# Final phase: prefetch of the saved x1 groups on the sync queue, with one load semaphore per buffer half

A Trainium2 kernel in raw Bass, reviewed for correctness before it was run.

## The reference

~~~python
import numpy as np
import jax
import jax.numpy as jnp
def _softmax(x, axis=-1):
    return jax.nn.softmax(x, axis=axis)
def _gelu(x):
    return jax.nn.gelu(x, approximate=True)
def _silu(x):
    return jax.nn.silu(x)
def _sigmoid(x):
    return jax.nn.sigmoid(x)
def _layernorm(x, axis=-1, eps=1e-05):
    m = jnp.mean(x, axis=axis, keepdims=True)
    v = jnp.var(x, axis=axis, keepdims=True)
    return (x - m) / jnp.sqrt(v + eps)
def _scatter_add(tgt, idx, src, axis=0):
    return tgt.at[idx].add(src)
def _segment_sum(src, seg, n):
    return jax.ops.segment_sum(src, seg, n)
kernel_name = 'mk_decoder_postln_d1_seqx_r4_cb35d7'
def setup_inputs(seed: int=0):
    np.random.seed(seed)
    _w = jnp.asarray
    def _rec_inputs():
        import jax
        import jax.numpy as jnp
        _rk = jax.random.key(seed)
        x = -9.806e-05 + 1 * jax.random.normal(jax.random.fold_in(_rk, 1), (4, 1024, 256), jnp.float32)
        _lenS = 1024 - jax.random.randint(jax.random.fold_in(_rk, 7), (4,), 0, max(1, 1024 // 4) + 1, jnp.int32)
        _lenS2 = 64 - jax.random.randint(jax.random.fold_in(_rk, 8), (4,), 0, max(1, 64 // 4) + 1, jnp.int32)
        _ctx_1024P = jax.random.normal(jax.random.fold_in(_rk, 11), (4, 16, 256), jnp.float32)
        _ctx_1024c = jax.random.dirichlet(jax.random.fold_in(_rk, 511), 0.3 * jnp.ones((16,), jnp.float32), (4, 64))
        _ctx_1024t = jnp.einsum('bsk,bkd->bsd', _ctx_1024c, _ctx_1024P)
        _ctx_1024t = _ctx_1024t * jax.lax.rsqrt(jnp.mean(jnp.square(_ctx_1024t)) + 1e-12) * 0.953939
        ctx_1024 = -1.52775e-05 + 0.999936 * (_ctx_1024t + 0.3 * jax.random.normal(jax.random.fold_in(_rk, 611), (4, 64, 256), jnp.float32))
        return (x, ctx_1024)
    x, ctx_1024 = _rec_inputs()
    def _L0_attn_setup():
        import jax, jax.numpy as jnp
        import numpy as np
        LN_EPS = 1e-05
        def _forward(x, W_in, conv_w, conv_b, a_param, W_out, ln_w, ln_b):
            B, T, D = x.shape
            K = conv_w.shape[-1]
            proj = jnp.einsum('btd,ed->bte', x, W_in)
            gate, val = (proj[..., :D], proj[..., D:])
            g = jax.nn.sigmoid(gate)
            v = jax.lax.conv_general_dilated(val.transpose(0, 2, 1), conv_w, window_strides=(1,), padding=[(K // 2, K // 2)], feature_group_count=D, dimension_numbers=('NCH', 'OIH', 'NCH'))
            v = (v + conv_b[None, :, None]).transpose(0, 2, 1)
            a = jnp.tanh(a_param)
            gv = g * v
            def step(h, u):
                h = a * h + u
                return (h, h)
            h0 = jnp.zeros((B, D), dtype=x.dtype)
            _, y = jax.lax.scan(step, h0, gv.transpose(1, 0, 2))
            y = y.transpose(1, 0, 2)
            res = x + jnp.einsum('btd,ed->bte', y, W_out)
            mu = jnp.mean(res, axis=-1, keepdims=True)
            var = jnp.mean(jnp.square(res - mu), axis=-1, keepdims=True)
            return (res - mu) * jax.lax.rsqrt(var + LN_EPS) * ln_w + ln_b
        key = jax.random.key(seed)
        ks = jax.random.split(key, 6)
        B, T, D, K = (8, 512, 256, 5)
        x = jax.random.normal(ks[0], (B, T, D), dtype=jnp.float32)
        W_in = jax.random.normal(ks[1], (2 * D, D), dtype=jnp.float32) * (1.0 / np.sqrt(D))
        conv_w = jax.random.normal(ks[2], (D, 1, K), dtype=jnp.float32) * (1.0 / np.sqrt(K))
        conv_b = jax.random.normal(ks[3], (D,), dtype=jnp.float32) * 0.1
        a_param = jax.random.normal(ks[4], (D,), dtype=jnp.float32)
        W_out = jax.random.normal(ks[5], (D, D), dtype=jnp.float32) * (1.0 / np.sqrt(D))
        ln_w = jnp.ones((D,), dtype=jnp.float32)
        ln_b = jnp.zeros((D,), dtype=jnp.float32)
        return {'x': x, 'W_in': W_in, 'conv_w': conv_w, 'conv_b': conv_b, 'a_param': a_param, 'W_out': W_out, 'ln_w': ln_w, 'ln_b': ln_b}
    _L0_attn_all = _L0_attn_setup()
    _L0_attn_in = {k: v for k, v in _L0_attn_all.items() if k in ('W_in', 'conv_w', 'conv_b', 'a_param', 'W_out', 'ln_w', 'ln_b')}
    del _L0_attn_all
    def _L0_xattn_setup():
        import jax, jax.numpy as jnp
        import numpy as np
        D = 256
        NUM_ITERS = 3
        EPS = 1e-06
        SCALE = D ** (-0.5)
        def rmsnorm(x, w, eps=EPS):
            return x * jax.lax.rsqrt(jnp.mean(x * x, axis=-1, keepdims=True) + eps) * w
        def gru_cell(x, h, wih, whh, bih, bhh):
            gx = x @ wih.T + bih
            gh = h @ whh.T + bhh
            xr, xz, xn = jnp.split(gx, 3, axis=-1)
            hr, hz, hn = jnp.split(gh, 3, axis=-1)
            r = jax.nn.sigmoid(xr + hr)
            z = jax.nn.sigmoid(xz + hz)
            n = jnp.tanh(xn + r * hn)
            return (1.0 - z) * n + z * h
        key = jax.random.key(seed)
        ks = jax.random.split(key, 8)
        B, K, M, d = (8, 64, 1024, D)
        w_std = d ** (-0.5)
        return {'slots': jax.random.normal(ks[0], (B, K, d), jnp.float32), 'P': jax.random.normal(ks[1], (B, M, d), jnp.float32), 'Wq': jax.random.normal(ks[2], (d, d), jnp.float32) * w_std, 'Wk': jax.random.normal(ks[3], (d, d), jnp.float32) * w_std, 'Wv': jax.random.normal(ks[4], (d, d), jnp.float32) * w_std, 'gru_wih': jax.random.normal(ks[5], (3 * d, d), jnp.float32) * w_std, 'gru_whh': jax.random.normal(ks[6], (3 * d, d), jnp.float32) * w_std, 'gru_bih': jnp.zeros((3 * d,), jnp.float32), 'gru_bhh': jnp.zeros((3 * d,), jnp.float32), 'slot_norm_w': jnp.ones((d,), jnp.float32), 'input_norm_w': jnp.ones((d,), jnp.float32)}
    _L0_xattn_all = _L0_xattn_setup()
    _L0_xattn_in = {k: v for k, v in _L0_xattn_all.items() if k in ('Wq', 'Wk', 'Wv', 'gru_wih', 'gru_whh', 'gru_bih', 'gru_bhh', 'slot_norm_w', 'input_norm_w')}
    del _L0_xattn_all
    def _L0_ffn_setup():
        import jax, jax.numpy as jnp
        import numpy as np
        B, S, H, E = (2, 2048, 256, 8)
        SCALE = 0.5
        key = jax.random.key(seed)
        k1, k2 = jax.random.split(key)
        x = jax.random.normal(k1, (B, S, H), dtype=jnp.float32)
        gate_w = jax.random.normal(k2, (E, H), dtype=jnp.float32) * 0.02
        coeff = SCALE * (1.0 + 0.05 * jnp.arange(E, dtype=jnp.float32))
        expert_w = coeff[:, None, None] * jnp.eye(H, dtype=jnp.float32)
        return {'x': x, 'gate_w': gate_w, 'expert_w': expert_w}
    _L0_ffn_all = _L0_ffn_setup()
    _L0_ffn_in = {k: v for k, v in _L0_ffn_all.items() if k in ('gate_w', 'expert_w')}
    del _L0_ffn_all
    return {'x': x, 'ctx_1024': ctx_1024, 'L0_attn_W_in': _L0_attn_in['W_in'], 'L0_attn_conv_w': _L0_attn_in['conv_w'], 'L0_attn_conv_b': _L0_attn_in['conv_b'], 'L0_attn_a_param': _L0_attn_in['a_param'], 'L0_attn_W_out': _L0_attn_in['W_out'], 'L0_attn_ln_w': _L0_attn_in['ln_w'], 'L0_attn_ln_b': _L0_attn_in['ln_b'], 'L0_xattn_Wq': _L0_xattn_in['Wq'], 'L0_xattn_Wk': _L0_xattn_in['Wk'], 'L0_xattn_Wv': _L0_xattn_in['Wv'], 'L0_xattn_gru_wih': _L0_xattn_in['gru_wih'], 'L0_xattn_gru_whh': _L0_xattn_in['gru_whh'], 'L0_xattn_gru_bih': _L0_xattn_in['gru_bih'], 'L0_xattn_gru_bhh': _L0_xattn_in['gru_bhh'], 'L0_xattn_slot_norm_w': _L0_xattn_in['slot_norm_w'], 'L0_xattn_input_norm_w': _L0_xattn_in['input_norm_w'], 'L0_ffn_gate_w': _L0_ffn_in['gate_w'], 'L0_ffn_expert_w': _L0_ffn_in['expert_w']}
def reference(x, ctx_1024, L0_attn_W_in, L0_attn_conv_w, L0_attn_conv_b, L0_attn_a_param, L0_attn_W_out, L0_attn_ln_w, L0_attn_ln_b, L0_xattn_Wq, L0_xattn_Wk, L0_xattn_Wv, L0_xattn_gru_wih, L0_xattn_gru_whh, L0_xattn_gru_bih, L0_xattn_gru_bhh, L0_xattn_slot_norm_w, L0_xattn_input_norm_w, L0_ffn_gate_w, L0_ffn_expert_w):
    import jax
    import jax.numpy as jnp
    def _L0_attn_ref(x, W_in, conv_w, conv_b, a_param, W_out, ln_w, ln_b):
        import jax, jax.numpy as jnp
        import numpy as np
        LN_EPS = 1e-05
        def _forward(x, W_in, conv_w, conv_b, a_param, W_out, ln_w, ln_b):
            B, T, D = x.shape
            K = conv_w.shape[-1]
            proj = jnp.einsum('btd,ed->bte', x, W_in)
            gate, val = (proj[..., :D], proj[..., D:])
            g = jax.nn.sigmoid(gate)
            v = jax.lax.conv_general_dilated(val.transpose(0, 2, 1), conv_w, window_strides=(1,), padding=[(K // 2, K // 2)], feature_group_count=D, dimension_numbers=('NCH', 'OIH', 'NCH'))
            v = (v + conv_b[None, :, None]).transpose(0, 2, 1)
            a = jnp.tanh(a_param)
            gv = g * v
            def step(h, u):
                h = a * h + u
                return (h, h)
            h0 = jnp.zeros((B, D), dtype=x.dtype)
            _, y = jax.lax.scan(step, h0, gv.transpose(1, 0, 2))
            y = y.transpose(1, 0, 2)
            res = x + jnp.einsum('btd,ed->bte', y, W_out)
            mu = jnp.mean(res, axis=-1, keepdims=True)
            var = jnp.mean(jnp.square(res - mu), axis=-1, keepdims=True)
            return (res - mu) * jax.lax.rsqrt(var + LN_EPS) * ln_w + ln_b
        return _forward(x, W_in, conv_w, conv_b, a_param, W_out, ln_w, ln_b)
    def _L0_xattn_ref(slots, P, Wq, Wk, Wv, gru_wih, gru_whh, gru_bih, gru_bhh, slot_norm_w, input_norm_w):
        import jax, jax.numpy as jnp
        import numpy as np
        D = 256
        NUM_ITERS = 3
        EPS = 1e-06
        SCALE = D ** (-0.5)
        def rmsnorm(x, w, eps=EPS):
            return x * jax.lax.rsqrt(jnp.mean(x * x, axis=-1, keepdims=True) + eps) * w
        def gru_cell(x, h, wih, whh, bih, bhh):
            gx = x @ wih.T + bih
            gh = h @ whh.T + bhh
            xr, xz, xn = jnp.split(gx, 3, axis=-1)
            hr, hz, hn = jnp.split(gh, 3, axis=-1)
            r = jax.nn.sigmoid(xr + hr)
            z = jax.nn.sigmoid(xz + hz)
            n = jnp.tanh(xn + r * hn)
            return (1.0 - z) * n + z * h
        Pn = rmsnorm(P, input_norm_w)
        k_proj = Pn @ Wk.T
        v_proj = Pn @ Wv.T
        for _ in range(NUM_ITERS):
            sn = rmsnorm(slots, slot_norm_w)
            q_proj = sn @ Wq.T
            scores = jnp.einsum('bkd,bmd->bkm', q_proj, k_proj) * SCALE
            attn = jax.nn.softmax(scores, axis=-2)
            attn = attn / (jnp.sum(attn, axis=-1, keepdims=True) + EPS)
            updates = jnp.einsum('bkm,bmd->bkd', attn, v_proj)
            slots = gru_cell(updates, slots, gru_wih, gru_whh, gru_bih, gru_bhh)
        return slots
    def _L0_ffn_ref(x, gate_w, expert_w):
        import jax, jax.numpy as jnp
        import numpy as np
        B, S, H, E = (2, 2048, 256, 8)
        SCALE = 0.5
        scores = jnp.einsum('bsh,eh->bse', x, gate_w)
        chosen = jnp.argmax(scores, axis=-1)
        onehot = jax.nn.one_hot(chosen, gate_w.shape[0], dtype=x.dtype)
        expert_out = jnp.einsum('bsh,efh->bsef', x, expert_w)
        return x + jnp.einsum('bsef,bse->bsf', expert_out, onehot)
    x = _layernorm(x + _L0_attn_ref(x, L0_attn_W_in, L0_attn_conv_w, L0_attn_conv_b, L0_attn_a_param, L0_attn_W_out, L0_attn_ln_w, L0_attn_ln_b), axis=-1)
    x = _layernorm(x + _L0_xattn_ref(x, ctx_1024, L0_xattn_Wq, L0_xattn_Wk, L0_xattn_Wv, L0_xattn_gru_wih, L0_xattn_gru_whh, L0_xattn_gru_bih, L0_xattn_gru_bhh, L0_xattn_slot_norm_w, L0_xattn_input_norm_w), axis=-1)
    x = _layernorm(x + _L0_ffn_ref(x, L0_ffn_gate_w, L0_ffn_expert_w), axis=-1)
    return x
_drawn_inputs = setup_inputs
def setup_inputs(seed=0):
    import zlib
    import numpy as np
    out = dict(_drawn_inputs(seed))
    spreads = {'L0_attn_ln_w': (1.0, 0.2),
     'L0_attn_ln_b': (0.0, 0.1),
     'L0_xattn_gru_bih': (0.0, 0.1),
     'L0_xattn_gru_bhh': (0.0, 0.1),
     'L0_xattn_slot_norm_w': (1.0, 0.6),
     'L0_xattn_input_norm_w': (1.0, 0.2)}
    factors = {'L0_ffn_gate_w': 8.0}
    for name, (base, spread) in spreads.items():
        noise = np.random.default_rng([zlib.crc32(name.encode()), seed]).standard_normal(out[name].shape)
        drawn = base * np.exp(spread * noise) if base else spread * noise
        out[name] = jnp.asarray(drawn.astype(out[name].dtype))
    for name, factor in factors.items():
        out[name] = (out[name] * factor).astype(out[name].dtype)
    return out
~~~

## The kernel before

This version passed the check below.

Parts that the change does not touch are left out, as marked.

~~~python
from contextlib import ExitStack
import concourse.bass as bass
from concourse import mybir
ALU = mybir.AluOpType
ACT = mybir.ActivationFunctionType
F32 = mybir.dt.float32
F32R = mybir.dt.float32r
I32 = mybir.dt.int32
AX_X = mybir.AxisListType.X
P = 128
BANK = 512
EPS_LN = 1e-5
EPS_RMS = 1e-6
EPS_ATTN = 1e-6
B = 4
ITERS = 3
RSQRT_SEED = 0x5F3759DF
PASSES = ((0, 0), (1, 0), (0, 1))
def decoder_layer(nc, x, xT, ctxT, vecs, w_inT, w_outT, wq, wkT, wvT, wihT, whhT, gateT, expertT,
                  lnw, lnb, ident_in, order_in, out, x1_dram):
    TOK, D = x.shape
    M = ctxT.shape[1] // B
    T = TOK // B
    C = D // P
    J = T // BANK
    TJ = BANK // P
    NT = T // P
    G3 = wihT.shape[1]
    E = gateT.shape[1]
    K = 5
    HALO = K // 2
    V_CB, V_A, V_SN, V_IN, V_BIH, V_BHH = K, K + 1, K + 2, K + 3, K + 4, K + 7
    NV = K + 10
    STEPS = ITERS * B
    U = J * C
    SCALE = float(D) ** -0.5
    assert C == 2 and J == 2 and TJ == 4 and 2 * M == P and vecs.shape[2] == NV
    x_v = x.rearrange("(b t p) d -> p b t d", b=B, p=P)
    x1_v = x1_dram.rearrange("(b t p) d -> p b t d", b=B, p=P)
    out_v = out.rearrange("(b t p) d -> p b t d", b=B, p=P)
    xT_v = xT.rearrange("(c p) (b t) -> p c b t", p=P, b=B)
# ... lines 42 to 44 left out
    with root:
        def space(stack):
            def sb(name, shape, dt=F32):
                return stack.enter_context(nc.sbuf_tensor(name, shape, dt))
            return sb
        def sem(name):
            return root.enter_context(nc.semaphore(name))
        sb = space(root)
        psum = root.enter_context(nc.psum_tensor("psum", [P, 8, BANK], F32))
# ... lines 54 to 61 left out
        epsc = sb("epsc", [P, 2])
        consts_in, consts_set = sem("consts_in"), sem("consts_set")
        s_hi, s_lo, sq_done, ssum_done = sem("s_hi"), sem("s_lo"), sem("sq_done"), sem("ssum_done")
        def col(c, i):
            return vec[:, c, i:i + 1]
# ... lines 67 to 74 left out
        RSQRT_OPS = 12
        class Chain:
            def __init__(self, eng, s, base):
                self.eng, self.s, self.n = eng, s, base
            def __call__(self, ins):
                ins.then_inc(self.s, 1)
                self.n = self.n + 1
                self.eng.wait_ge(self.s, self.n)
        w1_in, w1_hi, w1_lo = sem("w1_in"), sem("w1_hi"), sem("w1_lo")
        x_in, xt_in, x_hi, x_lo = sem("x_in"), sem("xt_in"), sem("x_hi"), sem("x_lo")
        gate_mm, val_mm, gate_ev, val_ev = sem("gate_mm"), sem("val_mm"), sem("gate_ev"), sem("val_ev")
        tap_act, tap_pool, conv = sem("tap_act"), sem("tap_pool"), sem("conv")
        gated, scanned, y_hi, y_lo = sem("gated"), sem("scanned"), sem("y_hi"), sem("y_lo")
        out_mm, res_done, xb_done = sem("out_mm"), sem("res_done"), sem("xb_done")
        ln_chain, x1_ready, x1_saved = sem("ln_chain"), sem("x1_ready"), sem("x1_saved")
        x1_T, x1_ev = sem("x1_T"), sem("x1_ev")
        p1 = ExitStack()
        sb1 = space(p1)
# ... lines 93 to 114 left out
        GB, VB, OB, TB = 0, 2, 4, 6
        TAPS = K - 2
        def is_first(b):
            return isinstance(b, int) and b == 0
        def known(k):
            return isinstance(k, int)
        with nc.Block() as block:
            @block.sync
            def _(sp):
                sp.dma_start(xF[:], xT_v[:, :, 0]).then_inc(x_in, 16)
                sp.dma_start(raw_wi, chunks(w_inT)).then_inc(w1_in, 16)
                sp.dma_start(raw_wo, chunks(w_outT)).then_inc(w1_in, 16)
                sp.dma_start(vec[:], vecs).then_inc(consts_in, 16)
                sp.dma_start(ident[:], ident_in).then_inc(consts_in, 16)
                sp.dma_start(order[:], order_in).then_inc(consts_in, 16)
                sp.dma_start(lw[:], lnw.partition_broadcast(P)).then_inc(consts_in, 16)
                sp.dma_start(lb[:], lnb.partition_broadcast(P)).then_inc(consts_in, 16)
                sp.dma_start(xt[:], x_v[:, 0]).then_inc(xt_in, 16)
                def save_block(b, j):
                    sp.wait_ge(x1_ready, J * b + j + 1)
                    sp.dma_start(x1_v[:, b, j * TJ:(j + 1) * TJ], x1t[:]).then_inc(x1_saved, 16)
                def load_fm(b):
                    sp.wait_ge(x_lo, b)
                    sp.dma_start(xF[:], xT_v[:, :, b]).then_inc(x_in, 16)
                def load_tm(b):
                    save_block(b - 1, 0)
                    save_block(b - 1, 1)
                    sp.dma_start(xt[:], x_v[:, b]).then_inc(xt_in, 16)
                load_fm(1)
                with sp.Fori(1, B - 1) as b:
                    load_fm(b + 1)
                    load_tm(b)
                load_tm(B - 1)
                save_block(B - 1, 0)
                save_block(B - 1, 1)
                sp.wait_ge(x1_saved, 16 * J * B)
            @block.scalar
            def _(act):
# ... lines 153 to 212 left out
                def step(b):
                    values(b)
                    if not known(b) or b + 1 < B:
                        split_x(b + 1)
                    split_y(b)
# ... lines 218 to 224 left out
            def _(pool):
# ... lines 226 to 269 left out
                def step(b):
                    values(b)
                    if not known(b) or b + 1 < B:
                        split_x(b + 1)
                    add_bias(b - 1)
# ... lines 275 to 402 left out
        p1.close()
        ctx_in, w2_in = sem("ctx_in"), sem("w2_in")
        ctx_sq, ctx_ms, ctx_ln, ctx_rs, ctx_n = (
            sem("ctx_sq"), sem("ctx_ms"), sem("ctx_ln"), sem("ctx_rs"), sem("ctx_n"))
        k_mm, k_ev, v_mm, v_ev = sem("k_mm"), sem("k_ev"), sem("v_mm"), sem("v_ev")
        fold_mm, fold_ev, fold_hi, fold_lo = sem("fold_mm"), sem("fold_ev"), sem("fold_hi"), sem("fold_lo")
        vp_mm, vp_hi, vp_lo, wh_hi, wh_lo = sem("vp_mm"), sem("vp_hi"), sem("vp_lo"), sem("wh_hi"), sem("wh_lo")
        bias_set = sem("bias_set")
        p2 = ExitStack()
        sb2 = space(p2)
# ... lines 413 to 426 left out
        HG = G3 // 2
        mean_f = mean_r[:].bitcast(F32)
        with nc.Block() as block:
            @block.sync
            def _(sp):
                sp.dma_start(cx[:], chunks(ctxT)).then_inc(ctx_in, 16)
                sp.dma_start(whh_r[:], chunks(whhT)).then_inc(w2_in, 16)
                for w, src in ((wk_r, wkT), (wv_r, wvT), (wq_r, wq), (wih_r, wihT)):
                    sp.dma_start(w[:], chunks(src)).then_inc(ctx_in, 16)
            @block.scalar
            def _(act):
# ... lines 438 to 523 left out
        score_mm, scaled, topped, exped, inverted = (
            sem("score_mm"), sem("scaled"), sem("topped"), sem("exped"), sem("inverted"))
        stack_hi, stack_lo, d_mm, d_ln, d_rd = sem("stack_hi"), sem("stack_lo"), sem("d_mm"), sem("d_ln"), sem("d_rd")
        attn_done, at_hi, at_lo = sem("attn_done"), sem("at_hi"), sem("at_lo")
        r_mm, hn_mm, xn_mm, z_mm = sem("r_mm"), sem("hn_mm"), sem("xn_mm"), sem("z_mm")
        r_act, z_act, n_act, t_dve, t2_dve = sem("r_act"), sem("z_act"), sem("n_act"), sem("t_dve"), sem("t2_dve")
        d_pool, e_dve, s_dve = sem("d_pool"), sem("e_dve"), sem("s_dve")
        ss_hi, ss_lo, ss_mm, ss_ln, rstd_done = (
            sem("ss_hi"), sem("ss_lo"), sem("ss_mm"), sem("ss_ln"), sem("rstd_done"))
        tmp = ExitStack()
        sb4 = space(tmp)
# ... lines 535 to 543 left out
        LOW = slice(M, P)
        R_B, HN_B, XN_B, Z_B, S_B, Q_B = 0, 1, 2, 3, 4, 6
        def blk(j):
            return slice(j * BANK, (j + 1) * BANK)
        with nc.Block() as block:
            @block.tensor
            def _(pe):
                def scores(k, b):
                    pe.wait_ge(s_hi, J * k + J)
                    pe.wait_ge(s_lo, J * k + J)
                    if not (known(k) and k == 0):
                        pe.wait_ge(d_ln, k)
                    for j in range(J):
# ... lines 557 to 566 left out
                def mean_squares(f):
                    pe.wait_ge(ss_lo, f + 1)
                    if not (known(f) and f == 0):
                        pe.wait_ge(ss_ln, f)
                    for j in range(J):
# ... lines 572 to 575 left out
                def unit(k, b, q):
                    j, c = q // C, q % C
                    u = U * k + q
                    first = known(k) and k == 0 and q == 0
                    def hidden(gate):
                        return [(wh[w][:, i, gate * D + c * P:gate * D + (c + 1) * P], slots[d][:, i, b, blk(j)])
# ... lines 582 to 606 left out
                def step(k, b):
                    if not known(k) or k + 1 < STEPS:
                        scores(k + 1, (b + 1) % B)
                    unit(k, b, 0)
                    unit(k, b, 1)
                    if not known(k) or k + 1 < STEPS:
                        sums(k + 1)
                    unit(k, b, 2)
                    if not known(k) or k + 3 < STEPS:
                        mean_squares(k + 3)
                    unit(k, b, 3)
# ... lines 618 to 632 left out
            def _(act):
                def split_sums(f, b):
                    act.wait_ge(ssum_done, J * f + J)
                    if not (known(f) and f == 0):
                        act.wait_ge(ss_mm, f)
                    act.activation(ssp[0][:], rstd[:, b, :], ACT.Copy).then_inc(ss_hi, 1)
# ... lines 639 to 667 left out
                def finish(k, b, j):
                    act.wait_ge(s_dve, U * k + C * (j + 1))
                    act.activation(slots[0][:, :, b, blk(j)], snew[:, j, :, :], ACT.Copy).then_inc(s_hi, 1)
                    if not known(k) or k + B < STEPS:
                        act.activation(sq2[:, j, :, :], snew[:, j, :, :], ACT.Square).then_inc(sq_done, 1)
                def step(k, b):
                    last = known(k) and k + 1 >= STEPS
                    r_gate(k, 0)
                    if not last:
                        exponentials(k + 1)
                    if not known(k) or k + 2 < STEPS:
                        rms(k + 2, (b + 2) % B)
                    nz_gates(k, 0)
                    if not known(k) or k + 3 < STEPS:
                        split_sums(k + 3, (b + 3) % B)
                    r_gate(k, 1)
# ... lines 684 to 710 left out
            def _(pool):
# ... lines 712 to 715 left out
                    pool.tensor_tensor(db[:, c, :], slots[0][:, c, b, blk(j)].bitcast(F32), nb[:, c, :],
                                       ALU.subtract).then_inc(d_pool, 1)
                    pool.wait_ge(d_pool, 2 * u + 1)
                    pool.tensor_tensor(db[:, c, :], db[:, c, :], slots[1][:, c, b, blk(j)].bitcast(F32),
                                       ALU.add).then_inc(d_pool, 1)
                def finish(k, b, j):
                    m = J * (k + B) + j
                    pool.wait_ge(s_hi, m + 1)
                    pool.tensor_tensor(slots[1][:, :, b, blk(j)], snew[:, j, :, :],
                                       slots[0][:, :, b, blk(j)].bitcast(F32), ALU.subtract).then_inc(s_lo, 1)
                    if not known(k) or k + B < STEPS:
                        pool.wait_ge(sq_done, m + 1)
                        pool.tensor_tensor(rstd[:, b, blk(j)], sq2[:, j, 0, :], sq2[:, j, 1, :],
                                           ALU.add).then_inc(ssum_done, 1)
                def step(k, b):
                    for q in range(U):
                        difference(k, b, q)
                    for j in range(J):
                        finish(k, b, j)
                for b in range(B):
                    step(b, b)
                with pool.Fori(1, ITERS - 1) as it:
                    for b in range(B):
                        step(B * it + b, b)
                for b in range(B):
                    step(B * (ITERS - 1) + b, b)
            @block.vector
            def _(dve):
                def split_sums(f, b):
                    dve.wait_ge(ss_hi, f + 1)
                    dve.tensor_tensor(ssp[1][:], rstd[:, b, :], ssp[0][:].bitcast(F32), ALU.subtract).then_inc(ss_lo, 1)
                def tops(k, b):
                    dve.wait_ge(rstd_done, k + 1)
                    for j in range(J):
                        dve.wait_ge(score_mm, J * k + j + 1)
                        dve.tensor_tensor(sc[:, blk(j)], psum[:, S_B + j, :], rstd[:, b, blk(j)],
                                          ALU.mult).then_inc(scaled, 1)
                    dve.wait_ge(scaled, J * k + J)
                    dve.reduce_max(small[:, 0:1], sc[:], AX_X).then_inc(topped, 1)
                    dve.wait_ge(topped, 2 * k + 1)
                    dve.tensor_scalar(small[:, 1:2], small[:, 0:1], -1.0, None, ALU.mult).then_inc(topped, 1)
                def weights(k):
                    dve.wait_ge(exped, k + 1)
                    dve.reciprocal(small[:, 3:4], small[:, 2:3]).then_inc(inverted, 1)
                    dve.wait_ge(inverted, k + 1)
                    dve.tensor_scalar(stack[:], sc[:], small[:, 3:4], None, ALU.mult).then_inc(stack_hi, 1)
                    dve.wait_ge(stack_hi, k + 1)
                    dve.scalar_tensor_tensor(out=stack[LOW, :], in0=sc[LOW, :], scalar=small[LOW, 3:4],
                                             in1=stack[LOW, :].bitcast(F32), op0=ALU.mult,
                                             op1=ALU.subtract).then_inc(stack_lo, 1)
                def attention(k):
                    dve.wait_ge(d_rd, k + 1)
                    dve.scalar_tensor_tensor(out=an[:], in0=sc[:], scalar=small[:, 3:4], in1=rd[:],
                                             op0=ALU.mult, op1=ALU.mult).then_inc(attn_done, 1)
                def attention_lo(k, b):
                    a = at[b % 2]
                    dve.wait_ge(at_hi, k + 1)
                    dve.tensor_tensor(a[LOW, :], an[LOW, :], a[LOW, :].bitcast(F32), ALU.subtract).then_inc(at_lo, 1)
                def candidate(k, q):
                    c, u = q % C, U * k + q
                    dve.wait_ge(r_act, u + 1)
                    dve.wait_ge(hn_mm, u + 1)
                    dve.scalar_tensor_tensor(out=tb[:, c, :], in0=psum[:, HN_B, :], scalar=col(c, V_BHH + 2),
                                             in1=rb[:, c, :], op0=ALU.add, op1=ALU.mult).then_inc(t_dve, 1)
                    dve.wait_ge(t_dve, u + 1)
                    dve.wait_ge(xn_mm, u + 1)
                    dve.tensor_tensor(tb[:, c, :], psum[:, XN_B, :], tb[:, c, :], ALU.add).then_inc(t2_dve, 1)
                def mix(k, q):
                    j, c, u = q // C, q % C, U * k + q
                    dve.wait_ge(z_act, u + 1)
                    dve.wait_ge(d_pool, 2 * u + 2)
                    dve.tensor_tensor(zb[:, c, :], zb[:, c, :], db[:, c, :], ALU.mult).then_inc(e_dve, 1)
                    dve.wait_ge(e_dve, u + 1)
                    dve.tensor_tensor(snew[:, j, c, :], nb[:, c, :], zb[:, c, :], ALU.add).then_inc(s_dve, 1)
                def step(k, b):
                    last = known(k) and k + 1 >= STEPS
                    if not last:
                        tops(k + 1, (b + 1) % B)
                    candidate(k, 0)
                    if not last:
                        weights(k + 1)
                    mix(k, 0)
                    if not known(k) or k + 3 < STEPS:
                        split_sums(k + 3, (b + 3) % B)
                    candidate(k, 1)
                    mix(k, 1)
                    if not last:
                        attention(k + 1)
                    candidate(k, 2)
                    if not last:
                        attention_lo(k + 1, b + 1)
                    mix(k, 2)
                    candidate(k, 3)
                    mix(k, 3)
                for f in range(3):
                    split_sums(f, f)
                tops(0, 0)
                weights(0)
                attention(0)
                attention_lo(0, 0)
                for b in range(B):
                    step(b, b)
                with dve.Fori(1, ITERS - 1) as it:
                    for b in range(B):
                        step(B * it + b, b)
                for b in range(B):
                    step(B * (ITERS - 1) + b, b)
        tmp.close()
        p2.close()
        w3_in, w3_hi, w3_lo = sem("w3_in"), sem("w3_hi"), sem("w3_lo")
        x1_in3, u_done, u_T, w_done, front_chain, back_chain, x2_done = (
            sem("x1_in3"), sem("u_done"), sem("u_T"), sem("w_done"), sem("front_chain"), sem("back_chain"),
            sem("x2_done"))
        x2_T, x2_hi, x2_lo, g_mm, route, e_mm = (
            sem("x2_T"), sem("x2_hi"), sem("x2_lo"), sem("g_mm"), sem("route"), sem("e_mm"))
        acc, out_ready, out_saved = sem("acc"), sem("out_ready"), sem("out_saved")
        p3 = ExitStack()
        sb5 = space(p3)
        ew = [sb5(f"w_expert{i}", [P, C, E * D], F32R) for i in range(2)]
        gw = [sb5(f"w_gate{i}", [P, C, E], F32R) for i in range(2)]
        ew_raw = sb5("w_expert_raw", [P, C, E * D])
        gw_raw = sb5("w_gate_raw", [P, C, E])
        x1g = sb5("x1_group", [P, 2, TJ, D])
        ub = sb5("slots_group", [P, 2, C, BANK])
        wg = sb5("residual_group", [P, TJ, D])
        x2g = sb5("x2_group", [P, 2, TJ, D])
        x2s = [sb5(f"x2_fm{i}", [P, 2, C, P], F32R) for i in range(2)]
        yg = sb5("y_group", [P, TJ, D])
        og = sb5("out_group", [P, 2, TJ, D])
        st3 = sb5("st3", [P, TJ, 6])
        mv3 = sb5("mv3", [P, TJ, 2])
        ln3 = sb5("ln3", [P, 2, TJ])
        sel = sb5("sel", [P, 2, 2, E])
        mx = sb5("mx", [P, 2, 2])
        spare3 = sb5("spare3", [P, 1])
        EP = E * D // BANK
        LN3_OPS = 2 + RSQRT_OPS
        T1, T2, EB = 0, 2, 4
        def group(b, j):
            if j + 1 < J:
                return b, j + 1
            return None if known(b) and b + 1 == B else (b + 1, 0)
        def nexttile(b, j, t):
            if t + 1 < TJ:
                return b, j, t + 1
            g_ = group(b, j)
            return g_ and (*g_, 0)
        def per_sequence(eng, step):
            step(0)
            with eng.Fori(1, B - 1) as b:
                step(b)
            step(B - 1)
        with nc.Block() as block:
            @block.sync
            def _(sp):
                def load(b, j):
                    sp.dma_start(x1g[:, j], x1_v[:, b, j * TJ:(j + 1) * TJ]).then_inc(x1_in3, 16)
                load(0, 0)
                sp.dma_start(gw_raw[:], chunks(gateT)).then_inc(w3_in, 16)
                sp.dma_start(ew_raw[:], chunks(expertT)).then_inc(w3_in, 16)
                def step(b):
                    for j in range(J):
                        i = J * b + j
                        g_ = group(b, j)
                        if g_:
                            sp.wait_ge(x1_in3, 16 * i + 16)
                            if not (known(b) and i == 0):
                                sp.wait_ge(w_done, TJ * i)
                            load(*g_)
                        sp.wait_ge(out_ready, i + 1)
                        sp.dma_start(out_v[:, b, j * TJ:(j + 1) * TJ], og[:, j]).then_inc(out_saved, 16)
                for b in range(B):
                    step(b)
                sp.wait_ge(out_saved, 16 * J * B)
            @block.gpsimd
            def _(pool):
                def step(b):
                    for j in range(J):
                        i = J * b + j
                        if not (known(b) and b == 0):
                            pool.wait_ge(u_T, TJ * (i - 1))
                        pool.tensor_tensor(ub[:, j], slots[0][:, :, b, blk(j)].bitcast(F32),
                                           slots[1][:, :, b, blk(j)].bitcast(F32), ALU.add).then_inc(u_done, 1)
                per_sequence(pool, step)
            @block.scalar
            def _(act):
                def split(b, j, t):
                    n = TJ * (J * b + j) + t
                    act.wait_ge(x2_T, n + 1)
                    if not (known(n) and n < 2):
                        act.wait_ge(e_mm, EP * (n - 1))
                    act.activation(x2s[0][:, t % 2], psum[:, T2 + t % 2, 0:D].rearrange("p (c t) -> p c t", c=C),
                                   ACT.Copy).then_inc(x2_hi, 1)
                act.wait_ge(w3_in, 32)
                act.activation(gw[0][:], gw_raw[:], ACT.Copy).then_inc(w3_hi, 1)
                act.activation(ew[0][:], ew_raw[:], ACT.Copy).then_inc(w3_hi, 1)
                split(0, 0, 0)
                def step(b):
                    for j in range(J):
                        for t in range(TJ):
                            nxt = nexttile(b, j, t)
                            if nxt:
                                split(*nxt)
                per_sequence(act, step)
            @block.tensor
            def _(pe):
                def slots_T(b, j, t):
                    i = J * b + j
                    n = TJ * i + t
                    if t == 0:
                        pe.wait_ge(u_done, i + 1)
                    if not (known(n) and n < 2):
                        pe.wait_ge(w_done, n - 1)
                    for c in range(C):
                        last = pe.transpose(psum[:, T1 + t % 2, c * P:(c + 1) * P], ub[:, j, c, t * P:(t + 1) * P],
                                            ident[:])
                    last.then_inc(u_T, 1)
                def x2_transpose(b, j, t):
                    i = J * b + j
                    n = TJ * i + t
                    if t == 0:
                        pe.wait_ge(x2_done, i + 1)
                    if not (known(n) and n < 2):
                        pe.wait_ge(x2_lo, n - 1)
                        pe.wait_ge(route, 4 * (n - 1))
                    for c in range(C):
                        last = pe.transpose(psum[:, T2 + t % 2, c * P:(c + 1) * P], x2g[:, j, t, c * P:(c + 1) * P],
                                            ident[:])
                    last.then_inc(x2_T, 1)
                def gate(b, j, t):
                    n = TJ * (J * b + j) + t
                    pe.wait_ge(x2_lo, n + 1)
                    todo = [(c, w, d) for c in range(C) for w, d in PASSES]
                    for i, (c, w, d) in enumerate(todo):
                        last = pe.matmul(psum[:, T2 + t % 2, D:D + E], x2s[d][:, t % 2, c, :], gw[w][:, c, :],
                                         start=i == 0, stop=i == len(todo) - 1)
                    last.then_inc(g_mm, 1)
                def expert(b, j, t, pairs):
                    n = TJ * (J * b + j) + t
                    for p in pairs:
                        if not (known(n) and n == 0):
                            pe.wait_ge(acc, E * (n - 1) + 2 * p + 2)
                        todo = [(c, w, d) for c in range(C) for w, d in PASSES]
                        for i, (c, w, d) in enumerate(todo):
                            last = pe.matmul(psum[:, EB + p, :], x2s[d][:, t % 2, c, :],
                                             ew[w][:, c, p * BANK:(p + 1) * BANK], start=i == 0,
                                             stop=i == len(todo) - 1)
                        last.then_inc(e_mm, 1)
                pe.wait_ge(w3_lo, 2)
                for t in range(TJ):
                    slots_T(0, 0, t)
                x2_transpose(0, 0, 0)
                gate(0, 0, 0)
                def step(b):
                    for j in range(J):
                        nxt = group(b, j)
                        for t in range(TJ):
                            if nxt and t < 2:
                                slots_T(*nxt, 2 * t)
                                slots_T(*nxt, 2 * t + 1)
                            tile = nexttile(b, j, t)
                            if tile:
                                x2_transpose(*tile)
                            expert(b, j, t, range(EP // 2))
                            if tile:
                                gate(*tile)
                            expert(b, j, t, range(EP // 2, EP))
                per_sequence(pe, step)
            @block.vector
            def _(dve):
                def residual(b, j, t):
                    i = J * b + j
                    n = TJ * i + t
                    if t == 0:
                        dve.wait_ge(x1_in3, 16 * i + 16)
                        if not (known(i) and i == 0):
                            dve.wait_ge(x2_done, i)
                    dve.wait_ge(u_T, n + 1)
                    dve.tensor_tensor(wg[:, t, :], psum[:, T1 + t % 2, 0:D], x1g[:, j, t, :],
                                      ALU.add).then_inc(w_done, 1)
                def statistics(link, src):
                    for t in range(TJ):
                        last = dve.bn_stats(st3[:, t, :], src[:, t, :])
                    link(last)
                    dve.memset(spare3[:], 0.0)
                    for t in range(TJ):
                        last = dve.bn_aggr(mv3[:, t, :], st3[:, t, :])
                    link(last)
                    rsqrt_steps(dve, link, mv3[:, :, 1], ln3[:, 0, :], ln3[:, 1, :], EPS_LN)
                def front_statistics(b, j):
                    i = J * b + j
                    dve.wait_ge(w_done, TJ * i + TJ)
                    statistics(Chain(dve, front_chain, LN3_OPS * i), wg)
                def front_x2(b, j):
                    i = J * b + j
                    for t in range(TJ):
                        last = dve.tensor_scalar(x2g[:, j, t, :], wg[:, t, :], mv3[:, t, 0:1], ln3[:, 0, t:t + 1],
                                                 ALU.subtract, ALU.mult)
                    last.then_inc(x2_done, 1)
                def split(b, j, t):
                    n = TJ * (J * b + j) + t
                    dve.wait_ge(x2_hi, n + 1)
                    dve.tensor_tensor(x2s[1][:, t % 2], psum[:, T2 + t % 2, 0:D].rearrange("p (c t) -> p c t", c=C),
                                      x2s[0][:, t % 2].bitcast(F32), ALU.subtract).then_inc(x2_lo, 1)
                def choose(b, j, t):
                    n = TJ * (J * b + j) + t
                    link = Chain(dve, route, 4 * n)
                    s, v = sel[:, t % 2], mx[:, t % 2]
                    scores = psum[:, T2 + t % 2, D:D + E]
                    dve.wait_ge(g_mm, n + 1)
                    link(dve.reduce_max(v[:, 0:1], scores, AX_X))
                    link(dve.scalar_tensor_tensor(out=s[:, 0, :], in0=scores, scalar=v[:, 0:1], in1=order[:],
                                                  op0=ALU.is_ge, op1=ALU.mult))
                    link(dve.reduce_max(v[:, 1:2], s[:, 0, :], AX_X))
                    link(dve.tensor_scalar(s[:, 1, :], s[:, 0, :], v[:, 1:2], None, ALU.is_equal))
                def combine(b, j, t, experts):
                    n = TJ * (J * b + j) + t
                    if t == 0 and 0 in experts and not (known(n) and n == 0):
                        dve.wait_ge(out_ready, J * b + j)
                    for e in experts:
                        dve.wait_ge(e_mm, EP * n + e // 2 + 1)
                        if e:
                            dve.wait_ge(acc, E * n + e)
                        dve.scalar_tensor_tensor(
                            out=yg[:, t, :], in0=psum[:, EB + e // 2, (e % 2) * D:(e % 2 + 1) * D],
                            scalar=sel[:, t % 2, 1, e:e + 1], in1=yg[:, t, :] if e else x2g[:, j, t, :],
                            op0=ALU.mult, op1=ALU.add).then_inc(acc, 1)
                def back(b, j):
                    i = J * b + j
                    dve.wait_ge(acc, E * TJ * (i + 1))
                    statistics(Chain(dve, back_chain, LN3_OPS * i), yg)
                    if not (known(b) and b == 0):
                        dve.wait_ge(out_saved, 16 * (i - 1))
                    for t in range(TJ):
                        last = dve.tensor_scalar(og[:, j, t, :], yg[:, t, :], mv3[:, t, 0:1], ln3[:, 0, t:t + 1],
                                                 ALU.subtract, ALU.mult)
                    last.then_inc(out_ready, 1)
                dve.wait_ge(w3_hi, 1)
                dve.tensor_tensor(gw[1][:], gw_raw[:], gw[0][:].bitcast(F32), ALU.subtract).then_inc(w3_lo, 1)
                dve.wait_ge(w3_hi, 2)
                dve.tensor_tensor(ew[1][:], ew_raw[:], ew[0][:].bitcast(F32), ALU.subtract).then_inc(w3_lo, 1)
                for t in range(TJ):
                    residual(0, 0, t)
                front_statistics(0, 0)
                front_x2(0, 0)
                split(0, 0, 0)
                choose(0, 0, 0)
                def step(b):
                    for j in range(J):
                        nxt = group(b, j)
                        for t in range(TJ):
                            if nxt and t < 2:
                                residual(*nxt, 2 * t)
                                residual(*nxt, 2 * t + 1)
                            if nxt and t == 2:
                                front_statistics(*nxt)
                                front_x2(*nxt)
                            tile = nexttile(b, j, t)
                            if tile:
                                split(*tile)
                            combine(b, j, t, range(E // 2))
                            if tile:
                                choose(*tile)
                            combine(b, j, t, range(E // 2, E))
                        back(b, j)
                per_sequence(dve, step)
        p3.close()
_NAMES = ['x', 'xT', 'ctxT', 'vecs', 'w_inT', 'w_outT', 'wq', 'wkT', 'wvT', 'wihT', 'whhT', 'gateT', 'expertT',
          'lnw', 'lnb', 'ident', 'order']
def kernel(x, ctx_1024, L0_attn_W_in, L0_attn_conv_w, L0_attn_conv_b, L0_attn_a_param, L0_attn_W_out, L0_attn_ln_w,
           L0_attn_ln_b, L0_xattn_Wq, L0_xattn_Wk, L0_xattn_Wv, L0_xattn_gru_wih, L0_xattn_gru_whh,
           L0_xattn_gru_bih, L0_xattn_gru_bhh, L0_xattn_slot_norm_w, L0_xattn_input_norm_w, L0_ffn_gate_w,
           L0_ffn_expert_w):
    import numpy as np
    import concourse.bacc as bacc
    from concourse import mybir
    from concourse.bass_utils import run_bass_kernel_spmd
    x_, ctx_ = np.asarray(x), np.asarray(ctx_1024)
    d = x_.shape[-1]
    rows = x_.reshape(-1, d)
    vecs = np.concatenate(
        [np.asarray(L0_attn_conv_w).reshape(d, -1)]
        + [np.asarray(v).reshape(-1, d).T for v in (L0_attn_conv_b, L0_attn_a_param, L0_xattn_slot_norm_w,
                                                    L0_xattn_input_norm_w, L0_xattn_gru_bih, L0_xattn_gru_bhh)],
        axis=1).reshape(2, 128, -1).transpose(1, 0, 2)
    experts = np.asarray(L0_ffn_expert_w)
    n_exp = experts.shape[0]
    arrays = {
# ... lines 1104 to 1111 left out
        'order': np.tile(np.arange(n_exp, 0, -1, dtype=np.float32), (128, 1)),
# ... lines 1113 to 1115 left out
    for name in _NAMES:
        a = np.ascontiguousarray(arrays[name])
        maps[f"in_{name}"] = a
        args.append(nc.dram_tensor(f"in_{name}", a.shape, mybir.dt.from_np(a.dtype), kind="ExternalInput").ap())
    out = nc.dram_tensor("out_0", rows.shape, mybir.dt.float32, kind="ExternalOutput").ap()
    x1 = nc.dram_tensor("x1_scratch", rows.shape, mybir.dt.float32, kind="Internal").ap()
# ... lines 1122 to 1125 left out
~~~

## The change

The last phase reads the saved first-layer activations back from DRAM in groups of four tiles, into the two halves of `x1g`. The change loads both halves of sequence 0 at the start, then refills a half with the next sequence once the residual adds have consumed it, so a load is issued well before its data are needed. Two loads can now be in flight at once, so each half gets its own completion semaphore, `x1_in3[j]`. The residual step waits on the semaphore of its own half, counted per sequence.

~~~diff
--- before.py
+++ after.py
@@ -822,10 +822,11 @@
                     step(B * (ITERS - 1) + b, b)
         tmp.close()
         p2.close()
         w3_in, w3_hi, w3_lo = sem("w3_in"), sem("w3_hi"), sem("w3_lo")
-        x1_in3, u_done, u_T, w_done, front_chain, back_chain, x2_done = (
-            sem("x1_in3"), sem("u_done"), sem("u_T"), sem("w_done"), sem("front_chain"), sem("back_chain"),
+        x1_in3 = [sem(f"x1_in3_{j}") for j in range(J)]
+        u_done, u_T, w_done, front_chain, back_chain, x2_done = (
+            sem("u_done"), sem("u_T"), sem("w_done"), sem("front_chain"), sem("back_chain"),
             sem("x2_done"))
         x2_T, x2_hi, x2_lo, g_mm, route, e_mm = (
             sem("x2_T"), sem("x2_hi"), sem("x2_lo"), sem("g_mm"), sem("route"), sem("e_mm"))
         acc, out_ready, out_saved = sem("acc"), sem("out_ready"), sem("out_saved")
@@ -868,21 +869,19 @@
         with nc.Block() as block:
             @block.sync
             def _(sp):
                 def load(b, j):
-                    sp.dma_start(x1g[:, j], x1_v[:, b, j * TJ:(j + 1) * TJ]).then_inc(x1_in3, 16)
+                    sp.dma_start(x1g[:, j], x1_v[:, b, j * TJ:(j + 1) * TJ]).then_inc(x1_in3[j], 16)
                 load(0, 0)
+                load(0, 1)
                 sp.dma_start(gw_raw[:], chunks(gateT)).then_inc(w3_in, 16)
                 sp.dma_start(ew_raw[:], chunks(expertT)).then_inc(w3_in, 16)
                 def step(b):
                     for j in range(J):
                         i = J * b + j
-                        g_ = group(b, j)
-                        if g_:
-                            sp.wait_ge(x1_in3, 16 * i + 16)
-                            if not (known(b) and i == 0):
-                                sp.wait_ge(w_done, TJ * i)
-                            load(*g_)
+                        if b + 1 < B:
+                            sp.wait_ge(w_done, TJ * (i + 1))
+                            load(b + 1, j)
                         sp.wait_ge(out_ready, i + 1)
                         sp.dma_start(out_v[:, b, j * TJ:(j + 1) * TJ], og[:, j]).then_inc(out_saved, 16)
                 for b in range(B):
                     step(b)
@@ -986,9 +985,9 @@
                 def residual(b, j, t):
                     i = J * b + j
                     n = TJ * i + t
                     if t == 0:
-                        dve.wait_ge(x1_in3, 16 * i + 16)
+                        dve.wait_ge(x1_in3[j], 16 * b + 16)
                         if not (known(i) and i == 0):
                             dve.wait_ge(x2_done, i)
                     dve.wait_ge(u_T, n + 1)
                     dve.tensor_tensor(wg[:, t, :], psum[:, T1 + t % 2, 0:D], x1g[:, j, t, :],
~~~

## The check

The check is the build for the chip, then a run in the instruction-level simulator with its race detector on. The run must end, and the outputs must be finite and agree with the reference within bounds. The ways it can end:

A. it passes
B. a data race: two accesses to the same memory (SBUF, PSUM or DRAM) that nothing orders, a PSUM bank conflict among them
C. a semaphore race: a wait that different increments can meet, or an increment or clear that is not ordered with a wait and can change what the wait sees
D. deadlock or hang: instructions wait on each other for ever, whether the build finds the cycle, the simulator stops, or the run times out
E. NaN or inf turns up in an output or on the way
F. wrong values: finite, but they differ from the reference by more than the check allows
G. a read of memory that was never written or still holds another tile's data, or an access out of bounds
H. the build refuses the kernel: no space, an operand or instruction that the hardware rules do not allow, or a check of the builder such as low-precision accumulation
I. the chip stops the program with an error

## The review, before the run

**Load semaphore counts.** `x1_in3[j]` receives 16 from `load(0, j)` and 16 from each `load(b + 1, j)` for b = 0, 1, 2, which makes 64. The consumer waits `dve.wait_ge(x1_in3[j], 16 * b + 16)`, giving 16, 32, 48 and 64. In the register loop `group` passes `(b, 1)` or `(b + 1, 0)`. The expression stays linear, like the old `16 * i + 16`. The wait for (3, 0) comes at b = 2, j = 1 and asks for 64, which matches.

**Mixed increments on one load semaphore.** The Trainium skill's DMA page warns that two DMAs in flight on one semaphore can satisfy a wait together. Here `load(b + 1, j)` follows `sp.wait_ge(w_done, TJ * (i + 1))`. That value needs all four residuals of group i, and those follow the vector engine's wait for `load(b, j)`. At most one load per semaphore is therefore in flight. The two opening loads use different semaphores.

**Overwrite of `x1g[:, j]`.** The only reader is `residual`, whose add increments `w_done` once per tile. Group i brings the count to 4i + 4, exactly the value awaited before the refill. Waiting for only 4i would have raced, but the code waits for 4(i + 1).

**Deadlock.** The sync engine runs: wait `w_done` 4, load (1,0), wait `out_ready` 1, store 0; wait `w_done` 8, load (1,1), wait `out_ready` 2, store 1; and so on.
- Residuals of group g run inside group g − 1. Their load is issued at sync trip g − 2, after `out_ready` has reached g − 2, which is earlier in vector order.
- `back` of group i needs store i − 2, which needs only `out_ready` i − 1 and earlier loads.
- For group 0, the sync queue issues `gw_raw` and `ew_raw` before its first wait, so `w3_in` reaches 32 and the tensor engine gets past `w3_lo`.
- For b = 3 the `b + 1 < B` guard skips the load. No cycle remains.

**Early write into `x1g[:, 1]`.** This load used to follow completion of `load(0, 0)` and now goes out at block entry. The space was used by earlier phases. `x1g[:, 0]`, `gw_raw` and `ew_raw` were already written at block entry. The Pool engine also reads `slots` from the previous block with no semaphore wait, so the accepted version already relies on ordering at the block boundary.

**DRAM source.** Phase one ends with `sp.wait_ge(x1_saved, 16 * J * B)` on the same engine, so x1 is complete before either opening load.

**Build and leftovers.** Every use of `x1_in3` in this phase is updated. The sync `step` runs over Python integers, so `b + 1 < B` is static. The visible code holds about a hundred semaphores, and the change adds one more. Shapes, PSUM banks, dtypes and arithmetic are unchanged.

**Least trusted place: `out_saved`.** `dve.wait_ge(out_saved, 16 * (i - 1))` guards the two halves of `og`. At i = 2 it asks for 16 while stores 0 and 1 may both have been issued on one semaphore.

In the old version `load(1, 0)` was queued after store 0, and the vector engine waited for it before `out_ready` 2. If queue order counts, that placed store 0 before store 1. Now `load(1, 0)` is queued before store 0, so this incidental link is gone.

If the checker treats one queue's completions as ordered, store 0 still supplies the first 16. If it ordered nothing between DMAs, the earlier version would already have been flagged. A model that orders each DMA ring separately would reject this version alone. In simulated time, a full group of work separates the two stores.

Chances: A 80%, B 4%, C 10%, D 2%, E 0.5%, F 1%, G 1%, H 1%, I 0.5%.

Forecast: A.

## The result

The version failed with a semaphore race.

~~~text
SemaphoreRace: DVE (I-8376) waits for semaphore $202 out_saved >= 96, which can be met by SP (I-5294) (incremented it to 96) and also by SP (I-5296) (incremented it to 112): on hardware the wait may pass after either.
~~~

## The repair

A later version passed the same check. Against the failing version:

~~~diff
--- before.py
+++ after.py
@@ -823,19 +823,20 @@
         tmp.close()
         p2.close()
         w3_in, w3_hi, w3_lo = sem("w3_in"), sem("w3_hi"), sem("w3_lo")
         x1_in3 = [sem(f"x1_in3_{j}") for j in range(J)]
         u_done, u_T, w_done, front_chain, back_chain, x2_done = (
             sem("u_done"), sem("u_T"), sem("w_done"), sem("front_chain"), sem("back_chain"),
             sem("x2_done"))
         x2_T, x2_hi, x2_lo, g_mm, route, e_mm = (
             sem("x2_T"), sem("x2_hi"), sem("x2_lo"), sem("g_mm"), sem("route"), sem("e_mm"))
-        acc, out_ready, out_saved = sem("acc"), sem("out_ready"), sem("out_saved")
+        acc, out_ready = sem("acc"), sem("out_ready")
+        out_saved = [sem(f"out_saved_{j}") for j in range(J)]
         p3 = ExitStack()
         sb5 = space(p3)
         ew = [sb5(f"w_expert{i}", [P, C, E * D], F32R) for i in range(2)]
         gw = [sb5(f"w_gate{i}", [P, C, E], F32R) for i in range(2)]
         ew_raw = sb5("w_expert_raw", [P, C, E * D])
         gw_raw = sb5("w_gate_raw", [P, C, E])
         x1g = sb5("x1_group", [P, 2, TJ, D])
         ub = sb5("slots_group", [P, 2, C, BANK])
         wg = sb5("residual_group", [P, TJ, D])
@@ -876,22 +877,23 @@
                 sp.dma_start(gw_raw[:], chunks(gateT)).then_inc(w3_in, 16)
                 sp.dma_start(ew_raw[:], chunks(expertT)).then_inc(w3_in, 16)
                 def step(b):
                     for j in range(J):
                         i = J * b + j
                         if b + 1 < B:
                             sp.wait_ge(w_done, TJ * (i + 1))
                             load(b + 1, j)
                         sp.wait_ge(out_ready, i + 1)
-                        sp.dma_start(out_v[:, b, j * TJ:(j + 1) * TJ], og[:, j]).then_inc(out_saved, 16)
+                        sp.dma_start(out_v[:, b, j * TJ:(j + 1) * TJ], og[:, j]).then_inc(out_saved[j], 16)
                 for b in range(B):
                     step(b)
-                sp.wait_ge(out_saved, 16 * J * B)
+                for j in range(J):
+                    sp.wait_ge(out_saved[j], 16 * B)
             @block.gpsimd
             def _(pool):
                 def step(b):
                     for j in range(J):
                         i = J * b + j
                         if not (known(b) and b == 0):
                             pool.wait_ge(u_T, TJ * (i - 1))
                         pool.tensor_tensor(ub[:, j], slots[0][:, :, b, blk(j)].bitcast(F32),
                                            slots[1][:, :, b, blk(j)].bitcast(F32), ALU.add).then_inc(u_done, 1)
@@ -1038,19 +1040,19 @@
                         dve.scalar_tensor_tensor(
                             out=yg[:, t, :], in0=psum[:, EB + e // 2, (e % 2) * D:(e % 2 + 1) * D],
                             scalar=sel[:, t % 2, 1, e:e + 1], in1=yg[:, t, :] if e else x2g[:, j, t, :],
                             op0=ALU.mult, op1=ALU.add).then_inc(acc, 1)
                 def back(b, j):
                     i = J * b + j
                     dve.wait_ge(acc, E * TJ * (i + 1))
                     statistics(Chain(dve, back_chain, LN3_OPS * i), yg)
                     if not (known(b) and b == 0):
-                        dve.wait_ge(out_saved, 16 * (i - 1))
+                        dve.wait_ge(out_saved[j], 16 * b)
                     for t in range(TJ):
                         last = dve.tensor_scalar(og[:, j, t, :], yg[:, t, :], mv3[:, t, 0:1], ln3[:, 0, t:t + 1],
                                                  ALU.subtract, ALU.mult)
                     last.then_inc(out_ready, 1)
                 dve.wait_ge(w3_hi, 1)
                 dve.tensor_tensor(gw[1][:], gw_raw[:], gw[0][:].bitcast(F32), ALU.subtract).then_inc(w3_lo, 1)
                 dve.wait_ge(w3_hi, 2)
                 dve.tensor_tensor(ew[1][:], ew_raw[:], ew[0][:].bitcast(F32), ALU.subtract).then_inc(w3_lo, 1)
                 for t in range(TJ):
~~~

## Why

**Reading the message.** Each store in the last phase adds 16 to `out_saved`, and the sync engine issues the stores in the order i = 0 to 7.
- The increment to 96 is the sixth store: i = 5, group (2, 1).
- The increment to 112 is the seventh: i = 6, group (3, 0).
- The wait for 96 is `dve.wait_ge(out_saved, 16 * (i - 1))` at i = 7, group (3, 1), the last such wait.

That wait is meant to show that store 5 has finished reading `og[:, 1]` before the half is rewritten. Store 6 is issued once `out_ready` reaches 7, which `back(3, 0)` signals earlier in vector order. Stores 5 and 6 may therefore both be outstanding on one semaphore when the wait runs.

**Why the earlier version passed.** The stores already shared one semaphore there. In trip i − 1, the old sync code queued the load of group i behind store i − 2. The vector engine waited for that load in `residual` of group i, before the `out_saved` wait in `back` of group i. If one queue's completions count as ordered, that wait showed store i − 2 finished. At i = 7, load 7 followed store 5. The link came from the loads, not from `out_saved`.

**What the change did.** `load(b + 1, j)` in trip i fetches group i + 2, ahead of store i. For a wait at i from 2 to 6, load i + 1 goes out in trip i − 1, behind store i − 2. Its data are awaited during group i, before `back` of group i, so a link remains. At i = 7 it would take a load of group 8, which does not exist. `if b + 1 < B:` is false for b = 3, and load 7 now precedes store 5 in trip 5. No later vector wait before this one is tied to anything queued behind store 5. Of the six waits, for 16 to 96, only the one for 96 loses its link, and that is the one named. The numbers I-5294 and I-5296 fit trip 6, where a single `out_ready` wait stands between the stores.

**The repair.** These lines remove the fault:
- `out_saved = [sem(f"out_saved_{j}") for j in range(J)]`
- `.then_inc(out_saved[j], 16)` on the store
- `dve.wait_ge(out_saved[j], 16 * b)`

Store (b, j) is the one that takes its semaphore past 16b, and it cannot be issued until `back(b, j)` has passed this wait and signalled `out_ready`. At the wait only b stores on that semaphore can exist, worth exactly 16b, so all must have completed. At i = 7 the wait is for 48: stores 1, 3 and 5, the stores that read this half.

This is a cure, because it no longer depends on the loads. The closing loop of waits for `16 * B` is the necessary companion of the split. The prefetch and the `x1_in3` lines stay as they were, so they need no undoing.

**Not settled.** The output does not state the checker's ordering rule. That a queue's completions count as ordered, whether as a whole or ring by ring, is inferred from the earlier pass and from 96 being the value reported. No run without the prefetch but with the last load moved was shown.

## On a chip

It could do harm: by the Trainium skill's DMA page, the SDMA engines of one transfer finish independently, so early increments from store 6 can bring the count to 96 while part of store 5 is outstanding, and the vector engine would then overwrite `og[:, 1]` under it. Store 6 is issued a whole group of work after store 5, and the overwrite in `back(3, 1)` comes almost a group later still, so one engine would have to lag until then. No chip run is shown.

## The review in hindsight

The review named the right semaphore, called it the least trusted place and gave C 10%, but forecast A. It even saw that the old load link, through load (1, 0), had gone for i = 2.

Two steps went wrong. First: "If the checker treats one queue's completions as ordered, store 0 still supplies the first 16." The result shows that either the checker does not order the two increments so, or their order is not enough for it. The review had just applied the rule about two DMAs in flight on one semaphore to `x1_in3`, and, though it saw two stores in flight on `out_saved`, did not carry the rule through there. What was needed was evidence, at the wait, that the earlier store had finished.

Second, only i = 2 was traced. There load (1, 1), queued in trip 1 behind store 0, still supplies a link through `residual`. Following the same link to i = 7 would have shown load (3, 1) ahead of store 5 in trip 5, and no load at all afterwards because of `if b + 1 < B:`. "In simulated time, a full group of work separates the two stores" is not an ordering and closed nothing.

## What to carry to other kernels

When loads are moved earlier on a queue, check the waits on every other semaphore of that queue's DMAs, because a load's wait may have been the only thing that the checker took as showing that an earlier store had finished. For each wait on a shared DMA semaphore, list the transfers that can already have been issued at that point: their increments together must not exceed the value awaited, or something else must show that the transfers it is meant for have finished, either before the wait or before any further transfer on that semaphore is issued. Trace the last trips too, where the prefetch stops. Here one semaphore per buffer half made the count exact, because the next store on a half cannot be issued before the wait has passed.
